# A change to a kernel

A Trainium2 kernel in Tile for eight cores. Each change is traced through the code before it is run; then its result is given, and at the end why.

## The inputs

From the reference program:

~~~python
kernel_name = 'mk_decoder_preln_d1_seqx_r4_e54141'
~~~

The reference program's inputs, by name, type and shape, before any split over the cores:

~~~text
x: bfloat16 [2, 512, 1024]
ctx_4096: bfloat16 [2, 1024, 1024]
L0_attn_Wq: bfloat16 [1024, 1024]
L0_attn_Wk: bfloat16 [1024, 256]
L0_attn_Wv: bfloat16 [1024, 256]
L0_attn_Wo: bfloat16 [1024, 1024]
L0_xattn_x1_scale: bfloat16 [1]
L0_xattn_x1_zp: bfloat16 [1]
L0_xattn_x2_scale: bfloat16 [1]
L0_xattn_x2_zp: bfloat16 [1]
L0_ffn_weight: bfloat16 [1024, 1024]
L0_ffn_bias: bfloat16 [1024]
~~~

## The kernel

This version passes the check below. Parts that the changes do not touch are left out, as marked.

~~~python
import ml_dtypes
import numpy as np
import concourse.bass as bass
import concourse.tile as tile
from concourse import mybir
from concourse.libnrt import (
    PhysicalAddress,
    get_dma_mask_from_physical,
    logical_to_physical_core_id,
)
F32 = mybir.dt.float32
BF16 = mybir.dt.bfloat16
FP16 = mybir.dt.float16
I32 = mybir.dt.int32
I16 = mybir.dt.int16
U8 = mybir.dt.uint8
ALU = mybir.AluOpType
ACTF = mybir.ActivationFunctionType
AX = mybir.AxisListType
ENG = mybir.EngineType
T = 512
D = 1024
NT = 4
KT = 8
HD = 32
P = 128
EPS = 1e-5
CHUNKS = (256, 256, 256, 256)
PIECES = ((0, 0, 512), (1, 0, 256), (1, 256, 256))
PIECES2 = ((0, 0, 256), (0, 256, 256), (1, 0, 256), (1, 256, 256))
SM_SCALE = 1.0 / float(np.sqrt(np.float32(HD)))
NORM2 = 72.0 * float(np.sqrt(HD))
def input_shard_spec():
    return {
        "x": ("core_a", None, None),
        "ctx_4096": ("core_a", ("core_b", "hbm"), None),
        "L0_attn_Wq": (None, ("core_b", "hbm")),
        "L0_attn_Wk": (None, ("core_b", "hbm")),
        "L0_attn_Wv": (None, ("core_b", "hbm")),
        "L0_ffn_weight": (("core_a", "core_b", "hbm"), None),
    }
def _rope_tables():
    inv = 1.0 / 500000.0 ** (np.arange(0, HD, 2, dtype=np.float32) / np.float32(HD))
    f = np.einsum("i,j->ij", np.arange(T, dtype=np.float32), inv.astype(np.float32))
    cos, sin = np.cos(f), np.sin(f)
    tab = np.concatenate([cos, cos, -sin, sin], axis=1).astype(np.float16)
    return np.ascontiguousarray(tab.reshape(NT, P, 2 * HD).transpose(1, 0, 2))
class _Peer:
    def __init__(self, arm):
        self.rank = arm.logical % 8
        self.base = arm.logical - self.rank
        self.node = arm.node_id_4
        self.phys = arm.pa.phys
    def to(self, r):
        ph = logical_to_physical_core_id(self.base + r, self.node, trn_type="TRN2")
        pa = PhysicalAddress.from_phys(ph)
        return pa.rid, pa.pnc, get_dma_mask_from_physical(self.phys, ph)
def _take(mask, taken, n):
    out = 0
    for e in range(16):
        if n and (mask & ~taken) >> e & 1:
            out |= 1 << e
            n -= 1
    assert n == 0
    return out
def kernel(tc: tile.TileContext, ins: dict, outs: list) -> None:
# ... lines 67 to 74 left out
    with (
        tc.tile_pool(name="per", bufs=1) as per,
        tc.tile_pool(name="wk", bufs=2) as wk,
    ):
        x_sb = per.tile([P, NT, D], BF16, name="x_sb")
        wqkv = per.tile([P, KT, 384], BF16, name="wqkv")
        wkv = per.tile([P, 2, KT, 64], BF16, name="wkv")
        wo = per.tile([P, KT, D], BF16, name="wo")
        craw = per.tile([P, 2, D], BF16, name="craw")
        cu8 = per.tile([P, 2, D], U8, name="cu8")
        cq = per.tile([P, 4, 2, D], FP16, name="cq")
        cqu = per.tile([P, 4, 2, D], U8, name="cqu")
        nrm = per.tile([P, NT, 10], F32, name="nrm")
        wf = per.tile([P, D], BF16, name="wf")
        wfi = per.tile([P, D], I16, name="wfi")
        wfh = per.tile([P, D], FP16, name="wfh")
        wfT = per.tile([P, KT, P], FP16, name="wfT")
        wfA = per.tile([P, 8, KT, P], FP16, name="wfA")
        bias_b = per.tile([P, D], BF16, name="bias_b")
        bias_q = per.tile([P, D], I16, name="bias_q")
        xres = per.tile([P, D], BF16, name="xres")
        rope = per.tile([P, NT, 2 * HD], FP16, name="rope")
        ident_b = per.tile([P, P], BF16, name="ident_b")
        ident_h = per.tile([P, P], FP16, name="ident_h")
        sc4 = per.tile([P, 4], BF16, name="sc4")
        sc = per.tile([P, 8], F32, name="sc")
        ones_b = per.tile([P, P], BF16, name="ones_b")
        ncs = per.tile([P, 384], F32, name="ncs")
        eps_t = per.tile([P, 1], F32, name="eps_t")
        mvo = per.tile([P, 2], F32, name="mvo")
        mvs = per.tile([P, NT, 2], F32, name="mvs")
        rss = per.tile([P, NT], F32, name="rss")
        cst = per.tile([P, 2], F32, name="cst")
        vaug = per.tile([P, NT, 2, HD + 1], BF16, name="vaug")
        qkT = per.tile([P, 4, NT, P], BF16, name="qkT")
        ctxS = per.tile([P, NT, 2, P], BF16, name="ctxS")
        ctxR = per.tile([P, 4, 2, P], BF16, name="ctxR")
        x1 = per.tile([P, D], F32, name="x1")
        x2 = per.tile([P, D], F32, name="x2")
        xh = per.tile([P, D], FP16, name="xh")
        xc = per.tile([P, D], F32, name="xc")
        qT = per.tile([P, KT, P], FP16, name="qT")
        gath = [per.tile([P, 8, n], BF16, name=f"gath{i}") for i, n in enumerate(CHUNKS)]
        dum = per.tile([P, T], BF16, name="dum")
        def ld_x(t):
            nc.sync.dma_start(out=x_sb[:, t, :], in_=x_d[t * P : (t + 1) * P, :])
# ... lines 121 to 131 left out
        nc.scalar.dma_start(out=rope[:], in_=rope_d[:, :, :])
        for i, nm in enumerate(("x1_scale", "x1_zp", "x2_scale", "x2_zp")):
            nc.gpsimd.dma_start(
                out=sc4[:, i : i + 1], in_=ins["L0_xattn_" + nm][:].partition_broadcast(P)
            )
        nc.scalar.preload_act_table_set("natural_log_exp_and_others")
        nc.vector.memset(eps_t[:], EPS)
        nc.vector.memset(cst[:, 0:1], float(np.log(256.0)))
        nc.vector.memset(cst[:, 1:2], -127.5 / 256.0)
        nc.vector.memset(dum[:], 0.0)
        nc.vector.memset(ones_b[:], 1.0)
        nc.vector.memset(vaug[:], 1.0)
        def prep_scalars():
            nc.vector.reciprocal(sc[:, 7:8], sc4[:, 0:1])
            nc.vector.reciprocal(sc[:, 2:3], sc4[:, 2:3])
            nc.gpsimd.tensor_scalar(sc[:, 1:2], sc4[:, 1:2], 1024.0, None, ALU.add)
            nc.gpsimd.tensor_copy(sc[:, 3:4], sc4[:, 3:4])
            nc.gpsimd.tensor_tensor(sc[:, 4:5], sc4[:, 0:1], sc4[:, 2:3], ALU.mult)
            nc.gpsimd.tensor_scalar(sc[:, 5:6], sc[:, 1:2], -1.0, None, ALU.mult)
            nc.gpsimd.tensor_scalar(sc[:, 6:7], sc4[:, 3:4], -1.0, None, ALU.mult)
            nc.scalar.activation(sc[:, 0:1], sc[:, 7:8], ACTF.Ln)
        def ln_stats(srcs):
            st = wk.tile([P, len(srcs), 6], F32, name="bnst", bufs=4)
            for i, s in enumerate(srcs):
                nc.vector.bn_stats(st[:, i, :], s)
            mv = wk.tile([P, 2], F32, name="mv", bufs=4)
            nc.vector.bn_aggr(mv[:], st[:])
            rs = wk.tile([P, 1], F32, name="rs", bufs=4)
            nc.scalar.activation(rs[:], mv[:, 1:2], ACTF.Ln, bias=eps_t[:])
            nc.scalar.activation(rs[:], rs[:], ACTF.Exp, scale=-0.5)
            return mv, rs
        with tc.collective(
            replica_groups=[list(range(8))],
            shared_outs=[mvs[:], wfA[:], ctxR[:], cqu[:]] + [g[:] for g in gath],
            sems=12,
        ) as cc:
            s_wf, s_ctx = cc.sems[0], cc.sems[1]
            s_cq = cc.sems[2]
            s_st = cc.sems[3]
            s_out = cc.sems[4:12]
            def tile_attention(ps):
                sq = wk.tile([P, NT, 10, HD], BF16, name="sq", bufs=1)
                full_t, cs_t, rp_t = {}, {}, {}
                mv0 = wk.tile([P, 2], F32, name="mv0", bufs=1)
                rs0 = wk.tile([P, 1], F32, name="rs0", bufs=1)
                mean_t = [mv0[:, 0:1]] + [mvs[:, t, 0:1] for t in range(1, NT)]
                rs_t = [rs0[:]] + [rss[:, t : t + 1] for t in range(1, NT)]
                tp_t, xT_t, mm_t, qk_t, pt_t, pv_t, cx_t = {}, {}, {}, {}, {}, {}, {}
                def warm(n):
                    wt = ps.tile([P, 384], F32, name="mm", bufs=1)
                    for _ in range(n):
                        nc.tensor.matmul(
                            wt[:], lhsT=dum[:, 0:P], rhs=dum[:, 0:384], start=True, stop=True
                        )
                def stats(x, mv):
                    st = wk.tile([P, 2, 6], F32, name="bnst", bufs=2)
                    for i in range(2):
                        nc.vector.bn_stats(st[:, i, :], x[:, 512 * i : 512 * i + 512])
                    nc.vector.bn_aggr(mv, st[:])
                def rstd_x(mv, rs):
                    nc.scalar.activation(rs, mv, ACTF.Ln, bias=eps_t[:])
                    nc.scalar.activation(rs, rs, ACTF.Exp, scale=-0.5)
                def peers(sem, src, dst):
                    for arm in tc.SwitchCoreId([ENG.Pool], n=256):
                        me = _Peer(arm)
# ... lines 197 to 210 left out
                def stat_send():
                    peers(s_st, mvo[:], lambda r: mvs[:, r, :])
                    for late in (craw, wo):
                        nc.gpsimd.memset(late[:, :, 0:1], 0.0)
                    for late in (wf, bias_b):
                        nc.gpsimd.memset(late[:, 0:1], 0.0)
                    nc.sync.dma_start(out=craw[:], in_=c_d.rearrange("(k p) n -> p k n", p=P))
                    nc.sync.dma_start(out=wf[:], in_=wf_d[:, :])
                    nc.sync.dma_start(out=wo[:], in_=wo_d[:, :].rearrange("(k p) n -> p k n", p=P))
                    nc.sync.dma_start(out=bias_b[:], in_=bias_d[:].partition_broadcast(P))
                    cc.wait_inc(s_st, 16, acquire=[mvs[:]])
                def trans(t):
                    xv = x_sb[:, t, :].rearrange("p (a k) -> p k a", k=KT)
                    xT_t[t] = wk.tile([P, KT, P], BF16, name="xT", bufs=3)
                    tp_t[t] = ps.tile([P, KT, P], BF16, name="tp", bufs=2)
                    for k in range(KT):
                        nc.tensor.transpose(tp_t[t][:, k, :], xv[:, k, :], ident_b[:])
                def trans_ev(t):
                    nc.scalar.copy(xT_t[t][:], tp_t[t][:])
                def colsum(c0, c1):
                    if c0 == 0:
                        cs_t[0] = ps.tile([P, 2, T], F32, name="s", bufs=2)
                    for k in range(KT):
                        w = wqkv[:, k, 0:256] if c0 == 0 else wkv[:, :, k, :]
                        nc.tensor.matmul(
                            cs_t[0][:, 0, c0:c1], lhsT=ones_b[:], rhs=w,
                            start=(k == 0), stop=(k == KT - 1),
                        )
                def colsum_ev():
                    nc.scalar.mul(ncs[:], cs_t[0][:, 0, 0:384], -1.0)
                def qkv_0():
                    mm_t[0] = ps.tile([P, 384], F32, name="mm", bufs=1)
                    for k in range(KT):
                        nc.tensor.matmul(
                            mm_t[0][:, 0:256], lhsT=xT_t[0][:, k, :], rhs=wqkv[:, k, 0:256],
                            start=(k == 0), stop=(k == KT - 1),
                        )
                def qkv_0b():
                    for k in range(KT):
                        nc.tensor.matmul(
                            mm_t[0][:, 256:384], lhsT=xT_t[0][:, k, :], rhs=wkv[:, :, k, :],
                            start=(k == 0), stop=(k == KT - 1),
                        )
                def qkv(t, k0=0, k1=KT):
                    if k0 == 0:
                        mm_t[t] = ps.tile([P, 384], F32, name="pv" if t % 2 else "mm", bufs=1)
                    for k in range(k0, k1):
                        nc.tensor.matmul(
                            mm_t[t][:], lhsT=xT_t[t][:, k, :], rhs=wqkv[:, k, :],
                            start=(k == 0), stop=(k == KT - 1),
                        )
                def evac(t):
                    qk_t[t] = wk.tile([P, 384], BF16, name="qk")
                    nc.vector.scalar_tensor_tensor(
                        qk_t[t][:], ncs[:], mean_t[t], mm_t[t][:], ALU.mult, ALU.add
                    )
                def scale_v(t):
                    nc.gpsimd.tensor_scalar(
                        vaug[:, t, :, 0:HD], qk_t[t][:, 320:384].rearrange("p (g d) -> p g d", g=2),
                        rs_t[t], None, ALU.mult,
                    )
                def scale_rope(t):
                    rp_t[t] = wk.tile([P, 2 * HD], BF16, name="rp", bufs=4)
                    nc.gpsimd.tensor_scalar(rp_t[t][:], rope[:, t, :], rs_t[t], None, ALU.mult)
                def norm_sq(t):
                    raw = qk_t[t][:]
                    nc.vector.tensor_tensor(sq[:, t, :, :], raw, raw, ALU.mult)
                def norm_sum(t):
                    nc.vector.tensor_reduce(nrm[:, t, :], sq[:, t, :, :], AX.X, ALU.add)
                def ropes(t):
                    qk = qk_t[t][:, 0:320].rearrange("p (a b c) -> p a b c", b=2, c=16)
                    cosb = rp_t[t][:, 0:HD].unsqueeze(1).to_broadcast([P, 10, HD])
                    r1 = wk.tile([P, 10, HD], BF16, name="r1")
                    r2 = wk.tile([P, 10, 2, 16], BF16, name="r2")
                    nc.vector.tensor_tensor(
                        r1[:], qk.rearrange("p a b c -> p a (b c)"), cosb, ALU.mult
                    )
                    for hf in range(2):
                        sb = rp_t[t][:, HD + 16 * hf : HD + 16 * hf + 16]
                        sb = sb.unsqueeze(1).to_broadcast([P, 10, 16])
                        nc.vector.tensor_tensor(r2[:, :, hf, :], qk[:, :, 1 - hf, :], sb, ALU.mult)
                    qr = wk.tile([P, 10, HD], BF16, name="qr", bufs=4)
                    nc.vector.tensor_tensor(
                        qr[:], r1[:], r2[:].rearrange("p a b c -> p a (b c)"), ALU.add
                    )
                    qk_t[t] = qr
                def qtrans(t):
                    tq = ps.tile([P, 4, P], BF16, name="tp", bufs=2)
                    for i in range(4):
                        if i < 2:
                            nc.tensor.transpose(
                                tq[:, i, :],
                                qk_t[t][:, 4 * i : 4 * i + 4, :].rearrange("p h d -> p (h d)"), ident_b[:],
                            )
                        else:
                            for c in range(0, P, HD):
                                nc.tensor.transpose(
                                    tq[c : c + HD, i, :], qk_t[t][:, 6 + i, :], ident_b[:],
                                    tile_position=(0, c),
                                )
                    nc.vector.tensor_copy(qkT[:, :, t, :], tq[:])
                def scores(t, j, last=False):
                    g, hh = divmod(j, 2)
                    w = (t + 1) * P
                    s = ps.tile([P, 2, T], F32, name="s", bufs=2)
                    for i in range(t + 1):
                        for h2 in range(2):
                            r = 32 * (2 * hh + h2)
                            nc.tensor.matmul(
                                s[:, h2, i * P : (i + 1) * P],
                                lhsT=qkT[r : r + 32, 2 + g, i, :],
                                rhs=qkT[r : r + 32, g, t, :],
                                start=True, stop=True, tile_position=(r, 0),
                            )
                    pt = wk.tile([P, 2, T], BF16, name="pt", bufs=14)
                    if last:
                        nc.scalar.activation(pt[:, :, w - P : w], s[:, :, w - P : w], ACTF.Exp, scale=SM_SCALE)
                        nc.scalar.activation(pt[:, :, 0 : w - P], s[:, :, 0 : w - P], ACTF.Exp, scale=SM_SCALE)
                    else:
                        nc.scalar.activation(pt[:, :, 0:w], s[:, :, 0:w], ACTF.Exp, scale=SM_SCALE)
                    pt_t[t, j] = pt
                def select(t, j):
                    dg = pt_t[t, j][:, :, t * P : (t + 1) * P]
                    nc.gpsimd.affine_select(
                        dg, dg, pattern=[[0, 2], [1, P]], compare_op=ALU.is_ge, fill=0.0,
                        base=0, channel_multiplier=-1,
                    )
                def values(t, j, d=0):
                    g, hh = divmod(j, 2)
                    def pv_tile(bank):
                        full = ps.tile([P, T], F32, name=bank, bufs=1)
                        full_t[t, g] = full_t[t, 1] = full
                        return full[:, 0 : 8 * (HD + 1)].rearrange("p (h c) -> p h c", h=8)
                    if j == 0:
                        bank = "pv" if t % 2 else "mm"
                        pv_t[t, 0] = pv_t[t, 1] = pv_tile(bank)
                    if (t, j) == (NT - 1, 2):
                        pv_t[t, 1] = ps.tile([P, 2, T], F32, name="s", bufs=2)[
                            :, 0, 0 : 8 * (HD + 1)
                        ].rearrange("p (h c) -> p h c", h=8)
                    for _ in range(d):
                        nc.tensor.matmul(
                            full_t[t, g][:, 8 * (HD + 1) :], lhsT=dum[:, 0:P],
                            rhs=dum[:, 8 * (HD + 1) :], start=True, stop=True,
                        )
                    for h2 in range(2):
                        for i in range(t + 1):
                            nc.tensor.matmul(
                                pv_t[t, g][:, 2 * j + h2, :],
                                lhsT=pt_t[t, j][:, h2, i * P : (i + 1) * P],
                                rhs=vaug[:, i, g, :],
                                start=(i == 0), stop=(i == t),
                            )
                def context(t, gs=(0, 2)):
                    g0, g1 = gs
                    pv = pv_t[t, g0][:, 4 * g0 : 4 * g1, :]
                    rl = wk.tile([P, 8], F32, name="rl", bufs=3)
                    rl = rl[:, 4 * g0 : 4 * g1]
                    nc.vector.reciprocal(rl.unsqueeze(2), pv[:, :, HD : HD + 1])
                    if t not in cx_t:
                        cx_t[t] = wk.tile([P, 2, P], BF16, name="cx")
                    nc.vector.tensor_tensor(
                        cx_t[t][:, g0:g1, :].rearrange("p g (h d) -> p (g h) d", d=HD),
                        pv[:, :, 0:HD], rl.unsqueeze(2).to_broadcast([P, 4 * (g1 - g0), HD]), ALU.mult,
                    )
                def context_t(t, gs=(0, 2)):
                    g0, g1 = gs
                    tcx = ps.tile([P, 2, P], BF16, name="tp", bufs=2)
                    for g in range(g0, g1):
                        nc.tensor.transpose(tcx[:, g, :], cx_t[t][:, g, :], ident_b[:])
                    nc.vector.tensor_copy(ctxS[:, t, g0:g1, :], tcx[:, g0:g1, :])
                def in_range():
                    g1 = wk.tile([P, NT * 10], BF16, name="g1")
                    nc.vector.tensor_scalar(
                        g1[:], nrm[:].rearrange("p t h -> p (t h)"), NORM2, None, ALU.is_le
                    )
                    return g1
                def count_ok(g1):
                    cnt = ps.tile([1, NT * 10], F32, name="tp", bufs=2)
                    nc.tensor.matmul(cnt[:], lhsT=ones_b[:, 0:1], rhs=g1[:], start=True, stop=True)
                    return cnt
                def count(cnt):
                    ok = wk.tile([1, 1], I32, name="ok")
                    with nc.allow_low_precision("counts up to 5120"):
                        nc.vector.tensor_reduce(ok[:], cnt[:], AX.X, ALU.add)
                    return ok
                def exact_attention():
                    mask = per.tile([P, NT, T], BF16, name="mask")
# ... lines 399 to 404 left out
                    with tc.For_i(0, 2 * NT) as m:
                        g, t = (m >> 2) & 1, m & 3
                        q = wk.tile([P, 1, P], BF16, name="qx")
                        k = wk.tile([P, 1, NT, P], BF16, name="kx")
                        v = wk.tile([P, NT, 1, HD + 1], BF16, name="vx")
# ... lines 410 to 412 left out
                        pv = ps.tile([P, 4, HD + 1], F32, name="pv", bufs=1)
                        for hh in range(2):
                            s = ps.tile([P, 2, T], F32, name="s", bufs=2)
# ... lines 416 to 422 left out
                            sm = wk.tile([P, 2, T], F32, name="sm", bufs=1)
                            mk = mask[:, bass.ds(t, 1), :]
                            nm = wk.tile([P, 2], F32, name="nmax")
# ... lines 426 to 431 left out
                            pe = wk.tile([P, 2, T], BF16, name="pe", bufs=1)
                            tp = ps.tile([P, 2, NT, P], BF16, name="tp", bufs=2)
# ... lines 434 to 441 left out
                            pT = wk.tile([P, 2, NT, P], BF16, name="pT", bufs=1)
# ... lines 443 to 450 left out
                        rl = wk.tile([P, 4], F32, name="rlx")
                        nc.vector.reciprocal(rl[:].unsqueeze(2), pv[:, :, HD : HD + 1])
                        cx = wk.tile([P, 4, HD], BF16, name="cxx")
# ... lines 454 to 456 left out
                        tcx = ps.tile([P, P], BF16, name="tp", bufs=2)
# ... lines 458 to 462 left out
                def ffn_bias():
                    nc.gpsimd.tensor_scalar(bias_q[:], bias_b[:], 256.0, 0.0, ALU.mult, ALU.add)
                def ffn_weight():
                    nc.vector.tensor_scalar(wfi[:], wf[:], 256.0, 0.0, ALU.mult, ALU.add)
                def ffn_weight_h():
                    nc.vector.tensor_copy(wfh[:], wfi[:])
                def ctx_quant(k):
                    nc.gpsimd.tensor_scalar(
                        cu8[:, k, :], craw[:, k, :], sc[:, 2:3], sc[:, 3:4], ALU.mult, ALU.add
                    )
                def ctx_send():
                    peers(
                        s_cq, cu8[:].rearrange("p k n -> p (k n)"),
                        lambda r: cqu[:, r, :, :].rearrange("p k n -> p (k n)"),
                    )
                    cc.wait_inc(s_cq, 16, acquire=[cqu[:]])
                def sc2(t, j, last=False):
                    scores(t, j)
                    scores(t, j + 1, last)
                def sel2(t, j):
                    select(t, j)
                    select(t, j + 1)
                def val2(t, j, d=0):
                    values(t, j, d)
                    values(t, j + 1, d)
                def norms(t):
                    norm_sq(t)
                    norm_sum(t)
# ... lines 491 to 508 left out
                evac(0)
                scale_v(0)
                trans(1)
                trans_ev(1)
                ropes(0)
                trans(2)
                rstd_x(mvs[:, :, 1], rss[:])
                trans_ev(2)
                prep_scalars()
                for t in range(1, NT):
                    scale_rope(t)
                qkv(1, 0, 2)
                qtrans(0)
                qkv(1, 2, 5)
                sc2(0, 0)
                qkv(1, 5, 8)
                evac(1)
                trans(3)
                trans_ev(3)
                ctx_quant(0)
                scale_v(1)
                ropes(1)
                qkv(2, 0, 3)
                sc2(0, 2)
                qkv(2, 3, 5)
                ffn_weight()
                qtrans(1)
                qkv(2, 5, 8)
                evac(2)
                sel2(0, 0)
                sel2(0, 2)
                scale_v(2)
                ctx_quant(1)
                sc2(1, 0)
                qkv(3, 0, 3)
                ropes(2)
                scores(1, 2)
                qkv(3, 3, 5)
                scores(1, 3)
                qtrans(2)
                qkv(3, 5, 8)
                evac(3)
                scale_v(3)
# ... lines 552 to 555 left out
                sel2(1, 2)
                val2(0, 0, 1)
                val2(0, 2, 1)
                qtrans(3)
                scores(2, 2)
                val2(1, 0, 1)
                scores(2, 3)
                sel2(2, 0)
                sel2(2, 2)
                context(0)
                val2(1, 2, 1)
                scores(3, 0)
                norms(0)
                norms(1)
                ffn_weight_h()
                context(1)
                val2(2, 0, 1)
                scores(3, 1)
                norms(2)
                norms(3)
                g1 = in_range()
                sel2(3, 0)
                context_t(0)
                val2(2, 2, 1)
                scores(3, 2)
                context(2)
                context_t(1)
                scores(3, 3, True)
                sel2(3, 2)
                cnt = count_ok(g1)
                values(3, 0)
                ok = count(cnt)
                values(3, 1)
                context_t(2)
                context(3, (0, 1))
                ok = nc.values_load(
                    ok[0:1, 0:1], engines=[ENG.PE, ENG.Activation, ENG.DVE, ENG.Pool, ENG.SP],
                    min_val=0, max_val=P * NT * 10,
                )
                values(3, 2)
                values(3, 3)
                context(3, (1, 2))
                context_t(3, (0, 1))
                context_t(3, (1, 2))
                with tc.If(ok < P * NT * 10):
                    exact_attention()
                ffn_bias()
            with (
                tc.tile_pool(name="psA", bufs=1, space=bass.MemoryType.PSUM) as ps,
                tc.manual_schedule(engines={ENG.PE, ENG.Activation, ENG.DVE, ENG.Pool}),
            ):
                tile_attention(ps)
            for arm in tc.SwitchCoreId([ENG.Pool], n=256):
                me = _Peer(arm)
                half = me.rank - me.rank % 4
                taken, trs = 0, []
                for j in range(4):
                    rid, pnc, mask = me.to(half + j)
                    m = _take(mask, taken, 4)
                    taken |= m
                    trs.append(
                        bass.RemoteDMATransfer(
                            dma_engine_mask=m,
                            srcs=[ctxS[:, j, :, :].rearrange("p g q -> p (g q)")],
                            dsts=[
                                bass.Dst(
                                    ctxR[:, me.rank % 4, :, :].rearrange("p g q -> p (g q)"),
                                    rid=rid, pnc=pnc, write_sem=s_ctx.sem,
                                )
                            ],
                        )
                    )
                cc.remote_dma_fused(trs)
            cc.wait_inc(s_ctx, 16, acquire=[ctxR[:]])
            def rstd(st, bias):
                mv = wk.tile([P, 2], F32, name="mv", bufs=4)
                nc.vector.bn_aggr(mv[:], st[:])
                rs = wk.tile([P, 1], F32, name="rs", bufs=4)
                nc.scalar.activation(rs[:], mv[:, 1:2], ACTF.Ln, bias=eps_t[:])
                nc.scalar.activation(rs[:], rs[:], ACTF.Exp, scale=-0.5, bias=bias)
                return mv[:, 0:1], rs
            with (
                tc.tile_pool(name="psB", bufs=1, space=bass.MemoryType.PSUM, reuse_waits="tile") as ps,
                tc.manual_schedule(engines={ENG.PE, ENG.Activation, ENG.DVE, ENG.Pool}),
            ):
                def warm(n):
                    wt = ps.tile([P, T], F32, name="wt", bufs=1)
                    for _ in range(n):
                        nc.tensor.matmul(wt[:], lhsT=dum[:, 0:P], rhs=dum[:], start=True, stop=True)
                def cols(k):
                    return slice(k[0] * P, k[1] * P)
                def transposes(src, k, tag):
                    tq = ps.tile([P, k[1] - k[0], P], FP16, name=tag, bufs=2 if tag == "tp" else 1)
                    for i in range(k[0], k[1]):
                        nc.tensor.transpose(tq[:, i - k[0], :], src[:, i * P : (i + 1) * P], ident_h[:])
                    return tq
                K0, K1, K2 = (0, 2), (2, 5), (5, 8)
                tw = ps.tile([P, KT, P], FP16, name="tp", bufs=2)
                for k in range(KT):
                    nc.tensor.transpose(tw[:, k, :], wfh[:, k * P : (k + 1) * P], ident_h[:])
                nc.scalar.copy(wfT[:], tw[:])
                inc = cc.remote_dma_broadcast_einops(
                    wfA[:].rearrange("p r k o -> p r (k o)"), wfT[:].rearrange("p k o -> p (k o)"),
                    remote_sem=s_wf, repeat="R p f -> S p R f",
                )
                cc.wait_inc(s_wf, inc, acquire=[wfA[:]])
                for i in range(KT):
                    dst, src = cq[:, i // 2, i % 2, :], cqu[:, i // 2, i % 2, :]
                    if i in (1, 4, 6):
                        nc.scalar.activation(dst, src, ACTF.Identity, bias=sc[:, 6:7])
                    else:
                        nc.vector.tensor_scalar(dst, src, sc[:, 6:7], None, ALU.add)
                a = [ps.tile([P, T], F32, name="acc", bufs=5) for _ in PIECES]
                st = wk.tile([P, len(PIECES), 6], F32, name="bnst2", bufs=2)
                for i, (n, c0, w) in enumerate(PIECES):
                    nc.tensor.matmul(
                        a[i][:, 0:w], lhsT=ident_b[:],
                        rhs=xres[:, n * T + c0 : n * T + c0 + w], start=True, stop=False,
                    )
                warm(1)
                for i, (n, c0, w) in enumerate(PIECES):
                    cs = slice(n * T + c0, n * T + c0 + w)
                    for k in range(KT):
                        nc.tensor.matmul(
                            a[i][:, 0:w], lhsT=ctxR[:, k // 2, k % 2, :], rhs=wo[:, k, cs],
                            start=False, stop=(k == KT - 1),
                        )
                    nc.vector.bn_stats(st[:, i, :], a[i][:, 0:w])
                    nc.scalar.copy(x1[:, cs], a[i][:, 0:w])
                warm(7)
                mean, rs = rstd(st, sc[:, 0:1])
                b = [ps.tile([P, T], F32, name="acc", bufs=5) for _ in PIECES2]
                def center(x):
                    nm = wk.tile([P, 1], F32, name="nm")
                    nc.vector.tensor_scalar(nm[:], mean, -1.0, None, ALU.mult)
                    nc.vector.tensor_scalar(xc[:, cols(K0)], x[:, cols(K0)], mean, None, ALU.subtract)
                    nc.gpsimd.tensor_scalar(
                        xc[:, cols(K1)], x[:, cols(K1)], 1.0, nm[:], ALU.mult, ALU.add
                    )
                    nc.vector.tensor_scalar(xc[:, cols(K2)], x[:, cols(K2)], mean, None, ALU.subtract)
                def clip2(eng, k):
                    eng.tensor_scalar(xh[:, cols(k)], xh[:, cols(k)], 1024.0, 1279.0, ALU.max, ALU.min)
                def mm2(i, k):
                    n, c0, w = PIECES2[i]
                    for kk in range(*k):
                        nc.tensor.matmul(
                            b[i][:, 0:w], lhsT=qT[:, kk, :],
                            rhs=cq[:, kk // 2, kk % 2, n * T + c0 : n * T + c0 + w],
                            start=(kk == 0), stop=(kk == K1[1] - 1),
                        )
                center(x1)
                nc.vector.tensor_scalar(
                    xh[:, cols(K0)], xc[:, cols(K0)], rs[:], sc[:, 1:2], ALU.mult, ALU.add
                )
                nc.gpsimd.tensor_scalar(
                    xh[:, cols(K1)], xc[:, cols(K1)], rs[:], sc[:, 1:2], ALU.mult, ALU.add
                )
                nc.scalar.activation(
                    xh[:, cols(K2)], xc[:, cols(K2)], ACTF.Identity, scale=rs[:], bias=sc[:, 1:2]
                )
                clip2(nc.vector, K0)
                clip2(nc.vector, K2)
                clip2(nc.vector, K1)
                t0 = transposes(xh, K0, "tp")
                nc.scalar.activation(qT[:, 0:2, :], t0[:], ACTF.Identity, bias=sc[:, 5:6])
                t2 = transposes(xh, K2, "wt")
                nc.vector.tensor_scalar(qT[:, 5:8, :], t2[:], sc[:, 5:6], None, ALU.add)
                t1 = transposes(xh, K1, "tp")
                nc.scalar.activation(qT[:, 2:5, :], t1[:], ACTF.Identity, bias=sc[:, 5:6])
                for k in (K0, K2, K1):
                    mm2(0, k)
                    mm2(1, k)
                st = wk.tile([P, len(PIECES2), 6], F32, name="bnst3", bufs=1)
                for i, (n, c0, w) in enumerate(PIECES2):
                    cs = slice(n * T + c0, n * T + c0 + w)
                    if i > 1:
                        for k in (K0, K2, K1):
                            mm2(i, k)
                    nc.vector.scalar_tensor_tensor(
                        x2[:, cs], b[i][:, 0:w], sc[:, 4:5], x1[:, cs], ALU.mult, ALU.add
                    )
                    nc.vector.bn_stats(st[:, i, :], x2[:, cs])
                warm(7)
                mean, rs = rstd(st, cst[:, 0:1])
                xi = per.tile([P, D], I16, name="xi")
                xT3 = per.tile([P, KT, P], FP16, name="xT3")
                parts = ((0, 0, 128), (0, 128, 256), (1, 0, 256), (2, 0, 256), (3, 0, 256))
                f = [ps.tile([P, T], F32, name="acc", bufs=5) for _ in parts]
                def ffn(i, k):
                    c, c0, c1 = parts[i]
                    o0 = sum(CHUNKS[:c]) + c0
                    for kk in range(*k):
                        nc.tensor.matmul(
                            f[i][:, 0 : c1 - c0], lhsT=xT3[:, kk, :],
                            rhs=wfA[:, o0 // P : (o0 + c1 - c0) // P, kk, :],
                            start=(kk == 0), stop=(kk == K1[1] - 1),
                        )
                def half3(k):
                    nc.vector.tensor_copy(xh[:, cols(k)], xi[:, cols(k)])
                center(x2)
                nc.vector.tensor_scalar(xi[:, cols(K0)], xc[:, cols(K0)], rs[:], None, ALU.mult)
                nc.gpsimd.tensor_scalar(
                    xi[:, cols(K1)], xc[:, cols(K1)], rs[:], 0.0, ALU.mult, ALU.add
                )
                nc.scalar.activation(xi[:, cols(K2)], xc[:, cols(K2)], ACTF.Copy, scale=rs[:])
                half3(K0)
                half3(K2)
                half3(K1)
                t0 = transposes(xh, K0, "tp")
                nc.scalar.copy(xT3[:, 0:2, :], t0[:])
                t2 = transposes(xh, K2, "wt")
                nc.vector.tensor_copy(xT3[:, 5:8, :], t2[:])
                t1 = transposes(xh, K1, "tp")
                nc.scalar.copy(xT3[:, 2:5, :], t1[:])
                for k in (K0, K2):
                    ffn(0, k)
                    ffn(1, k)
# ... lines 773 to 775 left out
                def post_a(i):
                    c, c0, c1 = parts[i]
                    w, o0 = c1 - c0, sum(CHUNKS[:c]) + c0
                    o1[i] = wk.tile([P, w], I16, name=f"o1{w}")
                    nc.scalar.activation(
                        o1[i][:], f[i][:, 0:w], ACTF.Identity,
                        bias=cst[:, 1:2], scale=1.0 / 256.0,
                    )
                    o2[i] = wk.tile([P, w], I16, name=f"o2{w}")
                    nc.vector.tensor_tensor(o2[i][:], o1[i][:], bias_q[:, o0 : o0 + w], ALU.add)
                def post_b(i):
                    c, c0, c1 = parts[i]
                    w, o0 = c1 - c0, sum(CHUNKS[:c]) + c0
                    nc.vector.scalar_tensor_tensor(
                        gath[c][:, 0, c0:c1], o2[i][:], 1.0 / 256.0, x2[:, o0 : o0 + w], ALU.mult, ALU.add
                    )
                post_a(0)
                post_a(1)
                post_b(0)
                post_b(1)
                for i in range(2, len(parts)):
                    for k in (K0, K2, K1):
                        ffn(i, k)
                    post_a(i)
                    post_b(i)
            for arm in tc.SwitchCoreId([ENG.Pool, ENG.SP], n=256):
                me = _Peer(arm)
                def store(c, r0, r1):
                    o0 = sum(CHUNKS[:c])
                    nc.sync.dma_start(
                        out=out_d[r0 * P : r1 * P, o0 : o0 + CHUNKS[c]].rearrange(
                            "(r p) n -> p r n", p=P
                        ),
                        in_=gath[c][:, r0:r1, :],
                    )
                if me.rank == 0:
                    store(0, 0, 1)
                    store(1, 0, 1)
                for c, w in enumerate(CHUNKS):
                    if me.rank:
                        rid, pnc, mask = me.to(0)
                        cc.remote_dma(
                            gath[c][:, me.rank, :], gath[c][:, 0, :],
                            remote_sem=s_out[2 * c + me.rank // 4],
                            pid=pnc, routing_id=rid, dma_engine_mask=_take(mask, 0, 8),
                        )
                    else:
                        for h in range(2):
                            r0 = 4 * h if h or c > 1 else 1
                            cc.wait_inc(
                                s_out[2 * c + h], 8 * (3 + h), acquire=[gath[c][:, max(r0, 1) : 4 * h + 4, :]]
                            )
                            store(c, r0, 4 * h + 4)
~~~

## The check

Each version is built for the chip and then run in the instruction-level simulator with its race detector on. The run must end, and the outputs must be finite and agree with the reference within bounds. A version can fail by a data race, a semaphore race, a deadlock, NaN or inf, wrong values, a read of memory that it has not written, or a refusal by the build. The simulator fills memory that was never written with NaN and refuses most reads of bytes that still belong to an earlier tile. Tile gives a tile its slot at its first write; tiles of one tag take their slots in the order in which the code first writes them, while other ready work may be reordered; a deadlock over slots is found when the kernel is built.

## Change 1, to the kernel above

~~~diff
--- before.py
+++ after.py
@@ -26,7 +26,7 @@
 P = 128
 EPS = 1e-5
 CHUNKS = (256, 256, 256, 256)
-PIECES = ((0, 0, 512), (1, 0, 256), (1, 256, 256))
+PIECES = ((0, 0, 512), (1, 0, 256), (1, 256, 128), (1, 384, 128))
 PIECES2 = ((0, 0, 256), (0, 256, 256), (1, 0, 256), (1, 256, 256))
 SM_SCALE = 1.0 / float(np.sqrt(np.float32(HD)))
 NORM2 = 72.0 * float(np.sqrt(HD))
@@ -136,20 +136,19 @@
             )
         nc.scalar.preload_act_table_set("natural_log_exp_and_others")
         nc.vector.memset(eps_t[:], EPS)
-        nc.vector.memset(cst[:, 0:1], float(np.log(256.0)))
+        nc.vector.memset(cst[:, 0:1], -0.5)
         nc.vector.memset(cst[:, 1:2], -127.5 / 256.0)
         nc.vector.memset(dum[:], 0.0)
         nc.vector.memset(ones_b[:], 1.0)
         nc.vector.memset(vaug[:], 1.0)
         def prep_scalars():
-            nc.vector.reciprocal(sc[:, 7:8], sc4[:, 0:1])
+            nc.vector.reciprocal(sc[:, 0:1], sc4[:, 0:1])
             nc.vector.reciprocal(sc[:, 2:3], sc4[:, 2:3])
             nc.gpsimd.tensor_scalar(sc[:, 1:2], sc4[:, 1:2], 1024.0, None, ALU.add)
             nc.gpsimd.tensor_copy(sc[:, 3:4], sc4[:, 3:4])
             nc.gpsimd.tensor_tensor(sc[:, 4:5], sc4[:, 0:1], sc4[:, 2:3], ALU.mult)
             nc.gpsimd.tensor_scalar(sc[:, 5:6], sc[:, 1:2], -1.0, None, ALU.mult)
             nc.gpsimd.tensor_scalar(sc[:, 6:7], sc4[:, 3:4], -1.0, None, ALU.mult)
-            nc.scalar.activation(sc[:, 0:1], sc[:, 7:8], ACTF.Ln)
         def ln_stats(srcs):
             st = wk.tile([P, len(srcs), 6], F32, name="bnst", bufs=4)
             for i, s in enumerate(srcs):
@@ -163,12 +162,12 @@
         with tc.collective(
             replica_groups=[list(range(8))],
             shared_outs=[mvs[:], wfA[:], ctxR[:], cqu[:]] + [g[:] for g in gath],
-            sems=12,
+            sems=10,
         ) as cc:
             s_wf, s_ctx = cc.sems[0], cc.sems[1]
             s_cq = cc.sems[2]
             s_st = cc.sems[3]
-            s_out = cc.sems[4:12]
+            s_out = cc.sems[4:10]
             def tile_attention(ps):
                 sq = wk.tile([P, NT, 10, HD], BF16, name="sq", bufs=1)
                 full_t, cs_t, rp_t = {}, {}, {}
@@ -225,8 +224,10 @@
                     tp_t[t] = ps.tile([P, KT, P], BF16, name="tp", bufs=2)
                     for k in range(KT):
                         nc.tensor.transpose(tp_t[t][:, k, :], xv[:, k, :], ident_b[:])
-                def trans_ev(t):
-                    nc.scalar.copy(xT_t[t][:], tp_t[t][:])
+                def trans_ev(t, parts=1):
+                    for k in range(0, KT, KT // parts):
+                        ks = slice(k, k + KT // parts)
+                        nc.scalar.copy(xT_t[t][:, ks, :], tp_t[t][:, ks, :])
                 def colsum(c0, c1):
                     if c0 == 0:
                         cs_t[0] = ps.tile([P, 2, T], F32, name="s", bufs=2)
@@ -373,12 +374,12 @@
                         cx_t[t][:, g0:g1, :].rearrange("p g (h d) -> p (g h) d", d=HD),
                         pv[:, :, 0:HD], rl.unsqueeze(2).to_broadcast([P, 4 * (g1 - g0), HD]), ALU.mult,
                     )
-                def context_t(t, gs=(0, 2)):
+                def context_t(t, gs=(0, 2), ev=nc.vector.tensor_copy):
                     g0, g1 = gs
                     tcx = ps.tile([P, 2, P], BF16, name="tp", bufs=2)
                     for g in range(g0, g1):
                         nc.tensor.transpose(tcx[:, g, :], cx_t[t][:, g, :], ident_b[:])
-                    nc.vector.tensor_copy(ctxS[:, t, g0:g1, :], tcx[:, g0:g1, :])
+                    ev(ctxS[:, t, g0:g1, :], tcx[:, g0:g1, :])
                 def in_range():
                     g1 = wk.tile([P, NT * 10], BF16, name="g1")
                     nc.vector.tensor_scalar(
@@ -509,7 +510,7 @@
                 evac(0)
                 scale_v(0)
                 trans(1)
-                trans_ev(1)
+                trans_ev(1, 2)
                 ropes(0)
                 trans(2)
                 rstd_x(mvs[:, :, 1], rss[:])
@@ -519,6 +520,7 @@
                     scale_rope(t)
                 qkv(1, 0, 2)
                 qtrans(0)
+                norms(0)
                 qkv(1, 2, 5)
                 sc2(0, 0)
                 qkv(1, 5, 8)
@@ -530,10 +532,11 @@
                 ropes(1)
                 qkv(2, 0, 3)
                 sc2(0, 2)
-                qkv(2, 3, 5)
+                qkv(2, 3, 6)
                 ffn_weight()
                 qtrans(1)
-                qkv(2, 5, 8)
+                qkv(2, 6, 8)
+                ffn_weight_h()
                 evac(2)
                 sel2(0, 0)
                 sel2(0, 2)
@@ -545,6 +548,7 @@
                 scores(1, 2)
                 qkv(3, 3, 5)
                 scores(1, 3)
+                norms(1)
                 qtrans(2)
                 qkv(3, 5, 8)
                 evac(3)
@@ -556,50 +560,53 @@
                 sel2(1, 2)
                 val2(0, 0, 1)
                 val2(0, 2, 1)
+                scores(2, 2)
                 qtrans(3)
-                scores(2, 2)
-                val2(1, 0, 1)
                 scores(2, 3)
                 sel2(2, 0)
                 sel2(2, 2)
                 context(0)
+                scores(3, 0)
+                val2(1, 0, 1)
                 val2(1, 2, 1)
-                scores(3, 0)
-                norms(0)
-                norms(1)
-                ffn_weight_h()
+                norms(2)
+                scores(3, 1)
                 context(1)
                 val2(2, 0, 1)
-                scores(3, 1)
-                norms(2)
                 norms(3)
                 g1 = in_range()
                 sel2(3, 0)
+                scores(3, 2)
+                scores(3, 3, True)
                 context_t(0)
                 val2(2, 2, 1)
-                scores(3, 2)
                 context(2)
                 context_t(1)
-                scores(3, 3, True)
                 sel2(3, 2)
                 cnt = count_ok(g1)
                 values(3, 0)
+                values(3, 1)
                 ok = count(cnt)
-                values(3, 1)
-                context_t(2)
                 context(3, (0, 1))
+                context_t(2, ev=nc.scalar.copy)
+                values(3, 2)
+                values(3, 3)
                 ok = nc.values_load(
                     ok[0:1, 0:1], engines=[ENG.PE, ENG.Activation, ENG.DVE, ENG.Pool, ENG.SP],
                     min_val=0, max_val=P * NT * 10,
                 )
-                values(3, 2)
-                values(3, 3)
                 context(3, (1, 2))
-                context_t(3, (0, 1))
+                context_t(3, (0, 1), nc.scalar.copy)
                 context_t(3, (1, 2))
                 with tc.If(ok < P * NT * 10):
                     exact_attention()
                 ffn_bias()
+                for i in range(KT):
+                    dst, src = cq[:, i // 2, i % 2, :], cqu[:, i // 2, i % 2, :]
+                    if i in (1, 4, 6):
+                        nc.scalar.activation(dst, src, ACTF.Identity, bias=sc[:, 6:7])
+                    else:
+                        nc.vector.tensor_scalar(dst, src, sc[:, 6:7], None, ALU.add)
             with (
                 tc.tile_pool(name="psA", bufs=1, space=bass.MemoryType.PSUM) as ps,
                 tc.manual_schedule(engines={ENG.PE, ENG.Activation, ENG.DVE, ENG.Pool}),
@@ -627,12 +634,11 @@
                     )
                 cc.remote_dma_fused(trs)
             cc.wait_inc(s_ctx, 16, acquire=[ctxR[:]])
-            def rstd(st, bias):
+            def rstd(st):
                 mv = wk.tile([P, 2], F32, name="mv", bufs=4)
                 nc.vector.bn_aggr(mv[:], st[:])
                 rs = wk.tile([P, 1], F32, name="rs", bufs=4)
-                nc.scalar.activation(rs[:], mv[:, 1:2], ACTF.Ln, bias=eps_t[:])
-                nc.scalar.activation(rs[:], rs[:], ACTF.Exp, scale=-0.5, bias=bias)
+                nc.gpsimd.tensor_scalar(rs[:], mv[:, 1:2], EPS, -0.5, ALU.add, ALU.pow)
                 return mv[:, 0:1], rs
             with (
                 tc.tile_pool(name="psB", bufs=1, space=bass.MemoryType.PSUM, reuse_waits="tile") as ps,
@@ -659,12 +665,6 @@
                     remote_sem=s_wf, repeat="R p f -> S p R f",
                 )
                 cc.wait_inc(s_wf, inc, acquire=[wfA[:]])
-                for i in range(KT):
-                    dst, src = cq[:, i // 2, i % 2, :], cqu[:, i // 2, i % 2, :]
-                    if i in (1, 4, 6):
-                        nc.scalar.activation(dst, src, ACTF.Identity, bias=sc[:, 6:7])
-                    else:
-                        nc.vector.tensor_scalar(dst, src, sc[:, 6:7], None, ALU.add)
                 a = [ps.tile([P, T], F32, name="acc", bufs=5) for _ in PIECES]
                 st = wk.tile([P, len(PIECES), 6], F32, name="bnst2", bufs=2)
                 for i, (n, c0, w) in enumerate(PIECES):
@@ -683,16 +683,20 @@
                     nc.vector.bn_stats(st[:, i, :], a[i][:, 0:w])
                     nc.scalar.copy(x1[:, cs], a[i][:, 0:w])
                 warm(7)
-                mean, rs = rstd(st, sc[:, 0:1])
+                mean, rs = rstd(st)
                 b = [ps.tile([P, T], F32, name="acc", bufs=5) for _ in PIECES2]
-                def center(x):
+                def center(x, gain):
                     nm = wk.tile([P, 1], F32, name="nm")
-                    nc.vector.tensor_scalar(nm[:], mean, -1.0, None, ALU.mult)
-                    nc.vector.tensor_scalar(xc[:, cols(K0)], x[:, cols(K0)], mean, None, ALU.subtract)
+                    nc.vector.tensor_scalar(nm[:], mean, gain, -1.0, ALU.mult, ALU.mult)
+                    nc.vector.tensor_scalar(
+                        xc[:, cols(K0)], x[:, cols(K0)], mean, gain, ALU.subtract, ALU.mult
+                    )
                     nc.gpsimd.tensor_scalar(
-                        xc[:, cols(K1)], x[:, cols(K1)], 1.0, nm[:], ALU.mult, ALU.add
-                    )
-                    nc.vector.tensor_scalar(xc[:, cols(K2)], x[:, cols(K2)], mean, None, ALU.subtract)
+                        xc[:, cols(K1)], x[:, cols(K1)], gain, nm[:], ALU.mult, ALU.add
+                    )
+                    nc.vector.tensor_scalar(
+                        xc[:, cols(K2)], x[:, cols(K2)], mean, gain, ALU.subtract, ALU.mult
+                    )
                 def clip2(eng, k):
                     eng.tensor_scalar(xh[:, cols(k)], xh[:, cols(k)], 1024.0, 1279.0, ALU.max, ALU.min)
                 def mm2(i, k):
@@ -703,7 +707,7 @@
                             rhs=cq[:, kk // 2, kk % 2, n * T + c0 : n * T + c0 + w],
                             start=(kk == 0), stop=(kk == K1[1] - 1),
                         )
-                center(x1)
+                center(x1, sc[:, 0:1])
                 nc.vector.tensor_scalar(
                     xh[:, cols(K0)], xc[:, cols(K0)], rs[:], sc[:, 1:2], ALU.mult, ALU.add
                 )
@@ -736,7 +740,7 @@
                     )
                     nc.vector.bn_stats(st[:, i, :], x2[:, cs])
                 warm(7)
-                mean, rs = rstd(st, cst[:, 0:1])
+                mean, rs = rstd(st)
                 xi = per.tile([P, D], I16, name="xi")
                 xT3 = per.tile([P, KT, P], FP16, name="xT3")
                 parts = ((0, 0, 128), (0, 128, 256), (1, 0, 256), (2, 0, 256), (3, 0, 256))
@@ -752,7 +756,7 @@
                         )
                 def half3(k):
                     nc.vector.tensor_copy(xh[:, cols(k)], xi[:, cols(k)])
-                center(x2)
+                center(x2, 256.0)
                 nc.vector.tensor_scalar(xi[:, cols(K0)], xc[:, cols(K0)], rs[:], None, ALU.mult)
                 nc.gpsimd.tensor_scalar(
                     xi[:, cols(K1)], xc[:, cols(K1)], rs[:], 0.0, ALU.mult, ALU.add
@@ -800,6 +804,8 @@
                     post_b(i)
             for arm in tc.SwitchCoreId([ENG.Pool, ENG.SP], n=256):
                 me = _Peer(arm)
+                def sem_of(c, r):
+                    return 2 * c + r // 4 if c < 2 else c + 2
                 def store(c, r0, r1):
                     o0 = sum(CHUNKS[:c])
                     nc.sync.dma_start(
@@ -816,13 +822,13 @@
                         rid, pnc, mask = me.to(0)
                         cc.remote_dma(
                             gath[c][:, me.rank, :], gath[c][:, 0, :],
-                            remote_sem=s_out[2 * c + me.rank // 4],
+                            remote_sem=s_out[sem_of(c, me.rank)],
                             pid=pnc, routing_id=rid, dma_engine_mask=_take(mask, 0, 8),
                         )
                     else:
-                        for h in range(2):
-                            r0 = 4 * h if h or c > 1 else 1
+                        for h in range(2) if c < 2 else (2,):
+                            r0, r1, n = ((1, 4, 3), (4, 8, 4), (0, 8, 7))[h]
                             cc.wait_inc(
-                                s_out[2 * c + h], 8 * (3 + h), acquire=[gath[c][:, max(r0, 1) : 4 * h + 4, :]]
+                                s_out[sem_of(c, r1 - 1)], 8 * n, acquire=[gath[c][:, max(r0, 1) : r1, :]]
                             )
-                            store(c, r0, 4 * h + 4)
+                            store(c, r0, r1)
~~~

### Trace

1. Diff in order.
- PIECES goes from 3 to 4; it touches psB tag "acc", `bnst2` and x1 columns.
- `cst[:, 0:1]` is now -0.5; `sc[:, 0:1]` is now a reciprocal; `sc[:, 7:8]` and the Ln go.
- Collective semaphores go from 12 to 10, and `s_out` has six.
- `trans_ev` takes `parts`; `context_t` takes `ev`.
- norms, `ffn_weight_h`, qkv(2) cuts, scores, values, `count` and `values_load` are reordered (tags tp, s, mm, pv, pt, cx).
- The cq conversion moves from psB to the end of `tile_attention`.
- `rstd` becomes one Pool add/pow; `center` takes a gain.
- `sem_of` and the final waits and stores change.

2. PIECES. Widths 512, 256, 128, 128 start at columns 0, 512, 768, 896 and end at 1024, so x1 is fully written. `bnst2` is sized by `len(PIECES)`. Unequal widths in `bn_aggr`: each 6-value record comes from `bn_stats`, and 512 beside 256 was already aggregated by the checked version, so counts are part of the record. PSUM in psB: tp 2, wt 1, acc 5, which is 8 banks, unchanged.

3. Does "acc" cycle? Slots: a0..a3 take 0..3, b0 takes 4, b1 takes 0, b2 takes 1, b3 takes 2, f0 takes 3, f1 takes 4, f2..f4 take 0..2. b1 needs a0 free, and its readers `bn_stats` and `nc.scalar.copy` precede `mm2`. f0 takes a3's bank, read before the second layer norm. f1 needs b0, read by the x2 `scalar_tensor_tensor`; f2 needs b1, likewise. First writes follow code order: b0, b1, b2, b3, then f0 to f4. No cycle.

4. Scalars. Before, the factor was exp(-0.5 ln(var+eps) + ln(1/scale)). Now `center(x1, sc[:, 0:1])` gives (x - mean)/scale, then times rs. `nm` is mean*gain*-1, so K1 is x*gain - mean*gain: the same value. For x2 the gain is 256.0, replacing ln 256. `cst[:, 0:1]` has no remaining reader, and `cst[:, 1:2]` keeps its value. `sc[:, 0:1]` is written by `reciprocal` in `prep_scalars`, long before its read. No printed line reads `sc[:, 7:8]` now.

5. Operand legality. `rstd` on Pool reads `mv` and writes `rs`, both SBUF F32, so the rule that GpSimd cannot reach PSUM is kept. The pointer scalars mean, gain and nm are all F32, so the equal-dtype rule holds. Does Pool accept `ALU.pow`? The Trainium skill does not say; it remains a small doubt. Pool's next reader of rs works on the same partitions, hence on the same Q7 core, and Tile orders the pair.

6. `trans_ev(1, 2)`: slices 0:4 and 4:8 cover KT = 8, after all eight transposes in code. qkv(2) is cut 0-3, 3-6, 6-8: start at k=0, stop at k=7, nothing skipped. The intervening `qtrans(1)` writes a tp bank, not mm, so its bit clearing misses the open group.

7. Moved norms. `norms(0)` follows `ropes(0)`, so `qk_t[0]` is already qr, [P,10,32], matching `sq[:, 0, :, :]`. `norms(1)` follows `ropes(1)`; norms(2) follows `ropes(2)`. `ropes(3)` is not in the printed lines, but `qtrans(3)` needs the three-dimensional qr and stands before `norms(3)`. All four norms precede `in_range`. qr has four slots for four tiles. `ffn_weight_h` follows `ffn_weight`, on the same engine, with Tile's dependency on wfi.

8. psA holds mm 1, pv 1, tp 2, s 2×2: 8 banks. Tag s: each score tile is emptied by its own Exp on ACT, with code order the same on PE and ACT, e.g. scores(2,2), (2,3), (3,0), (3,1), (3,2), (3,3), then the tile of `values(3, 2)`, which needs Exp(3,2) to have emptied its slot. Those Exps wait for PE scores already queued ahead. `scores(3, 0)` needs `qkT` for t=3: `qtrans(3)` is earlier, with `scores(2, 3)` between them, and its DVE copy stands before `context(0)`.

9. Tag pt, 14 slots, 16 tiles: (3,2) and (3,3) reuse (0,0) and (0,1), last read by `val2(0, 0, 1)`, well ahead of them on PE. Tags mm and pv: values(0) follows evac(2); values(1) follows evac(3); `val2(2, 0, 1)` follows context(0); `values(3, 0)` follows context(1). Does context(1) wait on something behind it? It needs `val2(1, 2, 1)`, which is earlier on PE and is preceded there only by scores. Closed.

10. Tag cx, two slots: context(2) reuses context(0)'s, and `context_t(0)` precedes it; context(3) reuses context(1)'s, and `context_t(1)` precedes it. Tag tp from there: ct0 A, ct1 B, cnt A, ct2 B, ct3a A, ct3b B. ct3a needs `count` done; `count` is on DVE before `context(3, (0, 1))` and needs only the cnt matmul. ct3b needs ACT's copy of ct2, queued before `values_load`. No ring of waits.

11. Evacuation by `nc.scalar.copy` reads bf16 PSUM into SBUF, legal for ScalarE. The two last `context_t` tiles are separate banks, and they write `ctxS[:, 3, 0:1]` and `[:, 3, 1:2]`. `context(3, (0, 1))` reads the pv bank while `values(3, 2)` writes an s bank: no collision. `values_load` still follows `count`.

12. cq move. The reader needs cqu from peers: `cc.wait_inc(s_cq, 16, acquire=[cqu[:]])` sits in `ctx_send`, whose call is in left-out lines. It must follow `ctx_quant(1)`, and the only such gap is lines 552 to 555, before the new loop. Could waiting there block the peers? Each peer's send comes from its own cu8, before its own cq loop; no cycle. `sc[:, 6:7]` is written in `prep_scalars`. The loop is outside the `If`, so it always runs, and cq is complete before `mm2`. Inside exact_attention some lines are left out; cq is independent of the printed ones.

13. Output semaphores. `cc.sems[4:10]` has indices 0 to 5. c=0: ranks 1-3 give 0, 4-7 give 1. c=1: 2 and 3. c=2: 4. c=3: 5. Receiver: h=0 waits for `sem_of(c, 3)` at 24, three senders at 8; h=1 for `sem_of(c, 7)` at 32, four senders; h=2 for c+2 at 56, seven senders. Each wait is the full total, so no subset can meet it. For c=2 the acquire is rows 1:8 and the store is rows 0:8; row 0 comes from the local `post_b`. For c=0,1 row 0 has its own stores. Every row is stored once.

14. Weighing: slots, counts and mathematics close. The riskiest new access is the earlier read of cqu, closed by the acquire in `ctx_send`; the leftover doubts are Pool's pow and that unseen call. The forecast is a pass.

Verdict before the run: it passes the check (chance of passing: 86 in 100).

### Result

The version was refused by the build.

~~~text
AssertionError: tensor_scalar on nc.gpsimd: op0=add and op1=pow must each be one of bypass, add, subtract, mult, max, min, is_equal, is_gt, is_ge, is_le, is_lt, the Pool engine's TENSOR_SCALAR op set (neuron-cc: NCC_IXCG966 "Instruction engine check failed (Pool)"; a bit-vector op pair is a Vector-engine-only form there, NCC_IBIR766). not_equal and the bit-vector ops run on nc.vector.tensor_scalar; divide, pow, mod and abs_max on neither engine's tensor_scalar
~~~

## Trying a fix

The message refuses a `tensor_scalar` on `nc.gpsimd` with op0=add and op1=pow. The change set this off in `rstd(st)`: `nc.gpsimd.tensor_scalar(rs[:], mv[:, 1:2], EPS, -0.5, ALU.add, ALU.pow)`. The add is in the printed Pool set, pow is not, and the message bars pow from the `tensor_scalar` of `nc.vector` too, so moving the line there cures nothing. Step 5 of the trace left this open as a doubt. No other printed line uses `ALU.pow`. A repair has to supply (var + EPS) to the power -0.5 by another legal form. ScalarE gives it as exp(-0.5 ln(var + EPS)), the pair that `rstd_x` already uses. The Exp takes no bias, because `center` now applies the gain, 1/scale or 256.0.

~~~diff
--- before.py
+++ after.py
@@ -639,5 +639,6 @@
                 nc.vector.bn_aggr(mv[:], st[:])
                 rs = wk.tile([P, 1], F32, name="rs", bufs=4)
-                nc.gpsimd.tensor_scalar(rs[:], mv[:, 1:2], EPS, -0.5, ALU.add, ALU.pow)
+                nc.scalar.activation(rs[:], mv[:, 1:2], ACTF.Ln, bias=eps_t[:])
+                nc.scalar.activation(rs[:], rs[:], ACTF.Exp, scale=-0.5)
                 return mv[:, 0:1], rs
             with (
~~~

No refused op pair remains in the printed lines. `rs` is again an F32 tile in SBUF, written by ACT after `bn_aggr`, and the gain enters once, in `center`. ACT waits there only for the statistics, which wait for nothing behind it. No slot or space total changes. The refusal came before any run, so the reordered psA section, the moved cq loop and the ten semaphores are still untested; their counts close by recount, which favours a pass. Chance of passing: 85 in 100.

The patched version passed the check.

The run confirms that the build accepts the `Ln`/`Exp` pair and that the whole patched version passes the simulator's check; it was not run on a chip. The patch cures the fault for the check, with the gain still in `center`. It gives up the move of this step from ScalarE to Pool, so Pool no longer computes `rs`, and it leaves the memset of `cst[:, 0:1]` without a printed reader.

## Why change 1 failed

Both operations of a `tensor_scalar` must be in the set that its engine allows for that instruction. This rule comes from the build's message. It depends on no shape, slot or order, so SBUF operands of F32 did not help. Before the change these lines were protected because `rstd` took the power through two ScalarE activations, a form to which that list does not apply.

On a chip. The build refuses this version, so no program exists and nothing reaches a chip.

The trace in hindsight. Step 5 met the fault and left it open. It asked "Does Pool accept `ALU.pow`?" and called this "a small doubt"; step 14 then forecast a pass, and the verdict put it at 86 in 100. An unsettled operation on a newly added instruction was treated as nearly legal.

The printed code gave two warnings. Every other printed `tensor_scalar` uses only `mult`, `add`, `subtract`, `max`, `min` or `is_le`, so `pow` had no precedent there. Step 4 also observed that `cst[:, 0:1]` "has no remaining reader", yet the change had just set it to -0.5, the same value that `rstd` wrote as an immediate. A constant that is freshly set and never read is a reason to look again at the line that uses its value. Neither clue states the rule, but together they called for a much lower number.

The other steps of the trace that weighed order, slots and semaphores led to no failure: the patched version passed with those parts unchanged. Step 12 does speak of waiting at `cc.wait_inc`. The call only declares the count; the later reads of `cqu` in the conversion loop are what wait. Step 9 says that `val2(1, 2, 1)` is preceded on PE "only by scores". `val2(1, 0, 1)` stands directly before it there, and `qtrans(3)` before that; both also stand before `context(1)` in the code, so this slip hides no wait on later work.

To carry over. When a change adds a `tensor_scalar` or alters its operations or its engine, check each of its two operations against that instruction's allowed set on that engine. `pow` is refused there on both Pool and Vector, while an `Ln` activation followed by an `Exp` with scale -0.5 gives the same power and was accepted by this build.
